# A change to a kernel

A Trainium2 kernel in raw Bass. Each change is traced through the code before it is run; then its result is given, and at the end why.

## The inputs

From the reference program:

~~~python
kernel_name = 'mk_conv_preact_d4_conv_nchw32_r2_b2d618'
~~~

The reference program's inputs, by name, type and shape:

~~~text
x: float32 [4, 32, 256, 256]
L0_conv_weight: float32 [32, 32, 3, 3]
L0_conv_bias: float32 [32]
L1_conv_weights1: float32 [32, 32, 32, 32]
L1_conv_weights2: float32 [32, 32, 32, 32]
L2_conv_conv_w: float32 [32, 32]
L2_conv_conv_b: float32 [32]
L3_conv_conv_w: float32 [1152, 201]
L3_conv_bn_gamma: float32 [1152]
L3_conv_bn_beta: float32 [1152]
L3_conv_bn_mean: float32 [1152]
L3_conv_bn_var: float32 [1152]
~~~

## The kernel

This version passes the check below. Parts that the changes do not touch are left out, as marked.

~~~python
import itertools
from contextlib import ExitStack
import concourse.bass as bass
from concourse import mybir
ALU = mybir.AluOpType
ACT = mybir.ActivationFunctionType
AX = mybir.AxisListType
F32 = mybir.dt.float32
BF16 = mybir.dt.bfloat16
F32R = mybir.dt.float32r
ds = bass.ds
B, C, H, W = 4, 32, 256, 256
P = 128
HO, WO = H // 2, W // 2
PW = WO + 2
IMG_N = (HO + 2) * PW
MODES = 32
RT = 4
NT = HO // RT
TILE = RT * WO
NPOOL = 5
KW = 52
TAPS3 = 9
FEAT = C * 3
EPS = 1e-5
NCH, CR = 8, 16
CN = CR * WO
L1PE = NT + 8 + 2
NPAIR = NT // 2
RP = 2 * RT
NBLK = HO // RP
UN = RT * PW
OUTS = [16 * (NT // 4 - (k > 1)) for k in range(4)]
ARENA = 27968
LINKS = 44
ADDS = 8 + 7
NADDS = ADDS * NPAIR
NTWO = 3 * NPAIR
MIX_AT = (0, 1, 2, 3, 8, 1, 0, 8, 2, 3, 8, 1, 4, 5, 6, 7)
MIX_DONE = (1, 0, 4, 2, 3, 7, 5, 6, 9, 8, 11, 10, 12, 14, 13, 15)
MIX_DVE = (1, 4, 7, 9, 11, 14)
MIX_POOL = (0, 2, 3, 5, 6, 8, 10, 12, 13, 15)
FR = RT + 1
FN = FR * PW
NSH = 6
MXR = 3 * 3 * 3 * WO
MXI = MXR // 3
NW5 = 15
FIRST = (18, 19, 23)
NORM_ACT, NORM_POOL = (0, 1, 2, 3, 5), (4, 6, 7)
NGN = len(NORM_ACT) + 1
EARLY = 32
AHEAD = 2
MAXV = 127.0
MAGIC = 12582912.0
MAX_ROWS = [(i, jj) for i in range(3) for jj in range(3)]
CST = {}
_n = 0
for _name, _w in (("ident", 128), ("group", 128), ("dftw", 2 * 64), ("dfth", 4 * 128), ("phase", 128),
                  ("idfth", 256), ("idftw", 128), ("dcmask", 128), ("edges", 9 * 25), ("twice", 2 * 128)):
    CST[_name] = (_n, _n + _w)
    _n += _w
CST_N = _n
def shifts(radius, m, n):
    found = [(d, 2 * d + m - n + radius) for d in (-1, 0, 1)]
    found = [(d, k) for d, k in found if 0 <= k <= 2 * radius]
    return found[0][0], found[0][1], len(found)
def pool_adds(k, n):
    return n if k == 0 else 8 + n - (n >= 3)
def pool_windows(parity):
    return [(i * H // NPOOL - parity + 1) // 2 for i in range(NPOOL)]
def build(nc, x, w0, b0, w2, w2t, b2, mixw, w3a, w3b, bn, cst, out):
    with ExitStack() as ctx:
        def sb(name, n, dt=F32):
            return ctx.enter_context(nc.sbuf_tensor(name, [P, n], dt))
        def sem(name):
            return ctx.enter_context(nc.semaphore(name))
# ... lines 78 to 87 left out
        bnst = sb("bnst", NT)
        small = sb("small", 288)
        psum = ctx.enter_context(nc.psum_tensor("psum", [P, 8, 512], F32))
        SMALL_BANK = 6
        bn_dram = nc.dram_tensor("bn_dram", (2, 9 * P), F32, kind="Internal").ap()
        mx_dram = nc.dram_tensor("mx_dram", (HO + 1, MXR), F32, kind="Internal").ap()
        grid = img[:, :].rearrange("p (r w) -> p r w", w=PW)
        def rows(r, n, c=1, w=WO):
            return grid[:, ds(r, n), c:c + w]
        def tile4(ap):
            return ap.rearrange("p (r w) -> p r w", w=WO)
        def cs(name, p0=0, p1=P):
            return consts[p0:p1, CST[name][0]:CST[name][1]]
        def wk(off, n, p0=0, p1=P):
            return work[p0:p1, off:off + n]
        used = [0]
        def col(n=1):
            used[0] += n
            assert used[0] <= 288
            return small[:, used[0] - n:used[0]]
# ... lines 108 to 111 left out
        mv, mom, ve, sd, rstd, tmp1, nmr, std = col(2), col(2), col(1), col(1), col(1), col(1), col(1), col(1)
# ... lines 113 to 115 left out
        sm2, sq2 = sums2[:, 0:17], sums2[:, 17:34]
        mq = col(1)
        small_sums = sums2.rearrange("p (s n) -> p s n", s=2)
# ... lines 119 to 122 left out
        def wkr(off, n):
            return workr[:, off:off + n]
# ... lines 125 to 135 left out
        CONV_BANKS = (6, 7, 0, 1)
# ... lines 137 to 145 left out
        win = wk(21616, 5 * HO)
# ... lines 147 to 158 left out
        third = wk(21104, TILE)
        unused = wk(22256, 4 * TILE)
        TERMS = ((3, (4, 5)), (1, (6, 7)), (0, (0, 2)), (2, (1, 3)))
        pairs = img[:, :].rearrange("p (t two w) -> p t two w", two=2, w=PW)
        def tap_parts(taps, radius, quads):
            ts = taps.rearrange("p (dy dx n o) -> p dy dx n o", dy=3, dx=3, n=4)
            for m2, m1, n2, n1 in itertools.product(range(2), repeat=4):
                if 2 * m2 + m1 in quads:
                    dy, ky, ny = shifts(radius, m1, n1)
                    dx, kx, nx = shifts(radius, m2, n2)
                    yield (ts[:, dy + 1:dy + 1 + ny, dx + 1:dx + 1 + nx, 2 * n2 + n1, :], slice(64 * m2 + 32 * m1, 64 * m2 + 32 * m1 + 32),
                           slice(ky, ky + 2 * ny - 1, 2), slice(kx, kx + 2 * nx - 1, 2))
        fsp = psum[:, 4:6, :].rearrange("p a n -> p (a n)")[:, 0:25 * C].rearrange("p (ky kx o) -> p ky kx o", ky=5, kx=5)
        def urow(t, i):
            return t[:, UN * i:UN * i + UN].rearrange("p (r w) -> p r w", w=PW)
        r_t = [wk(4 * 9 * PW * k, 4 * 9 * PW) for k in range(2)]
        a_t = [wk(9360 + 9 * PW * k, 9 * PW) for k in range(2)]
        b_t = [wk(11700 + 10 * PW * k, 10 * PW) for k in range(2)]
        gh = [wkr(14300 + 2 * FN * k, FN) for k in range(2)]
        gl = [wkr(14300 + 2 * FN * k + FN, FN) for k in range(2)]
        ys = [wkr(16900 + TILE * k, TILE) for k in range(2)]
        xp = [wkr(17924 + 2 * TILE * p, 2 * TILE) for p in range(2)]
        xs = [[xp[p][:, TILE * k:TILE * k + TILE] for k in range(2)] for p in range(2)]
        pd_t = [wk(19972 + 512 * k, 512) for k in range(6)]
        acc_t = [wk(23044 + 512 * k, 512) for k in range(4)]
# ... lines 184 to 199 left out
        s_conv0, s_xb, s_x1, s_sq0 = sem("s_conv0"), sem("s_xb"), sem("s_x1"), sem("s_sq0")
        s_gnin, s_gnps, s_ve, s_sd, s_rstd = sem("s_gnin"), sem("s_gnps"), sem("s_ve"), sem("s_sd"), sem("s_rstd")
# ... lines 202 to 205 left out
        s_inv, s_inva, s_invd, s_y1, s_x2 = sem("s_inv"), sem("s_inva"), sem("s_invd"), sem("s_y1"), sem("s_x2")
        s_pg, s_filt, s_fdiag, s_fsp, s_fbc, s_taps = (sem("s_pg"), sem("s_filt"), sem("s_fdiag"), sem("s_fsp"),
                                                       sem("s_fbc"), sem("s_taps"))
        s_conv2, s_x3, s_edge = sem("s_conv2"), sem("s_x3"), sem("s_edge")
        s_gn3, s_gn3p = sem("s_gn3"), sem("s_gn3p")
        s_mxp, s_mxr, s_mxz, s_mxd, s_mxe = sem("s_mxp"), sem("s_mxr"), sem("s_mxz"), sem("s_mxd"), sem("s_mxe")
        s_u, s_uh, s_ul, s_third, s_mid, s_sum2, s_sum1, s_clear, s_ones = (
            sem("s_u"), sem("s_uh"), sem("s_ul"), sem("s_third"), sem("s_mid"), sem("s_sum2"), sem("s_sum1"), sem("s_clear"), sem("s_ones"))
        s_ab3 = [sem(f"s_planes{k}") for k in range(2)]
        s_b0, s_gh, s_gl, s_shh, s_shl = (sem("s_shifted"), sem("s_gh"), sem("s_gl"), sem("s_shh"), sem("s_shl"))
        s_inr = [sem(f"s_inr{k}") for k in range(2)]
        s_odd = [sem(f"s_odd{k}") for k in range(2)]
        s_w5, s_parts, s_mxl = sem("s_w5"), sem("s_parts"), sem("s_mxl")
        s_half, s_fmax, s_two = sem("s_half"), sem("s_fmax"), sem("s_two")
        s_y3, s_pd, s_acc = sem("s_y3"), sem("s_pd"), sem("s_acc")
        s_out = [sem(f"s_out{k}") for k in range(4)]
        s_held, s_res, s_ident = sem("s_held"), sem("s_res"), sem("s_ident")
        def hold(eng, s, value):
            eng.wait_ge(s, value)
            eng.sem_inc(s_held, 1)
        V, A, G, T = nc.vector, nc.scalar, nc.gpsimd, nc.tensor
        sbk = psum[:, SMALL_BANK, :]
        class Chain:
            def __init__(self, eng, s, base):
                self.eng, self.s, self.base, self.n = eng, s, base, 0
            def __call__(self, ins):
                self.n += 1
                ins.then_inc(self.s, 1)
                self.eng.wait_ge(self.s, self.base + self.n)
        def load_maxima(eng, t8, p):
            eng.dma_start(xp[p][64:91, :].bitcast(F32).rearrange("p (r w) -> p r w", w=WO),
                          mx_dram.rearrange("r (n w) -> n r w", w=WO)[:, ds(t8, RP), :]).then_inc(s_odd[p], 16)
        def swapped(d, h):
            return psum[:, (0, 1, 7, 6)[2 * h + d], 256 * h:256 * h + 256]
        def normalised(b, e):
            if e in NORM_POOL:
                return s_gn3p, b * len(NORM_POOL) + NORM_POOL.index(e) + 1
            return s_gn3, b * NGN + NORM_ACT.index(e) + 2
        def weights_in(b, c):
            k = MIX_AT[c]
            return s_w[k], 16 * (b * MIX_AT.count(k) + MIX_AT[:c + 1].count(k))
        def product(c):
            w2o = wr[MIX_AT[c]].rearrange("p (o m) -> p o m", o=2)
            return w2o, w2o, spec[:, 512 * (c // 8):512 * (c // 8) + 512].unsqueeze(1).to_broadcast([P, 2, 512])
        block = ctx.enter_context(nc.Block())
        @block.sync
        def _(sp):
            sp.dma_start(bnc.rearrange("p (r n) -> p r n", n=TAPS3), bn.rearrange("r (p n) -> p r n", n=TAPS3)
                         ).then_inc(s_bnc, 16)
            for dst, src in ((consts[:, :], cst), (w0f, w0), (b0c, b0), (w2r[:, :], w2), (w2c[0:C, :], w2t), (b2c, b2),
                             (w3_raw[0][0:FEAT + TAPS3, :], w3a), (w3_raw[1][0:FEAT, :], w3b)):
                sp.dma_start(dst, src).then_inc(s_const, 16)
            sp.sem_inc(s_minmax, 2)
            sp.sem_inc(s_sums, 2)
# ... lines 260 to 268 left out
                def load_chunk(b, e):
                    sp.wait_ge(s_res, b * NT + (4 * e + 4))
                    sp.dma_start(rows(1 + CR * e, CR),
                                 x[b, :, CN * e:CN * (e + 1)].rearrange("p (r w) -> p r w", w=WO)
                                 ).then_inc(s_x[e], 16)
# ... lines 274 to 279 left out
                def load_weights(c):
                    k = MIX_AT[c]
                    sp.dma_start(wr[k], mixw[:, 1024 * c:1024 * c + 1024]).then_inc(s_w[k], 16)
# ... lines 283 to 291 left out
                def load_planes(u8, k):
                    n9 = ds(u8 * PW, 9 * PW)
                    sp.dma_start(a_t[k][0:32, :], img[0:32, n9]).then_inc(s_ab3[k], 16)
                    sp.dma_start(b_t[k][0:32, PW:10 * PW], img[32:64, n9]).then_inc(s_ab3[k], 16)
                    sp.dma_start(a_t[k][64:128, :], img[0:64, n9]).then_inc(s_ab3[k], 16)
                    sp.dma_start(a_t[k][32:64, :], img[64:96, n9]).then_inc(s_ab3[k], 16)
                    sp.dma_start(b_t[k][32:64, PW:10 * PW], img[96:128, n9]).then_inc(s_ab3[k], 16)
                    sp.dma_start(b_t[k][64:128, PW:10 * PW], img[64:128, n9]).then_inc(s_ab3[k], 16)
                def load_pixels(u8, k):
                    for q in range(4):
                        for n in range(4):
                            sp.dma_start(r_t[k][32 * n:32 * n + 32, 9 * PW * q:9 * PW * (q + 1)],
                                         img[32 * q:32 * q + 32, ds(u8 * PW, 9 * PW)]).then_inc(s_inr[k], 16)
                def store(n):
                    hold(sp, s_acc, b * NADDS + (n // 2 * ADDS + pool_adds(n % 2, 8) + 8))
                    sp.dma_start(out[b, :, TILE * n:TILE * n + TILE], acc_t[n % 4]).then_inc(s_out[n % 4], 16)
# ... lines 308 to 343 left out
            def bank(n):
                return psum[:, n, :]
            def image_row(r):
                return img[:, r * PW + 1:r * PW + 1 + WO]
# ... lines 348 to 354 left out
            def group_stats(b, g):
                pe.wait_ge(s_gnin, b * 3 + (g + 1))
                T.matmul(sbk[:, 0:2], cs("group"), mv, start=True, stop=True).then_inc(s_gnps, 1)
            def keep_clock(n, k):
                for _ in range(n):
                    T.matmul(bank(k), taps0[:, 0:P], taps0[:, 0:512], start=True, stop=True)
# ... lines 361 to 387 left out
                def across_rows(h):
                    pe.wait_ge(s_l1act, b * 22 + (18 + 4 * h))
                    pe.wait_ge(s_l1dve, b * 18 + 18)
                    for m1 in range(2):
                        for s in range(2):
                            mm = T.matmul(bank(h), hc[:, m1, s, :], av[:, m1, 16 * h:16 * h + 16, s, :],
                                          start=(m1 + s == 0), stop=(m1 + s == 2))
                    mm.then_inc(s_l1pe, 1)
# ... lines 396 to 418 left out
                def across_halves(i, h):
                    for d in range(2):
                        mm = T.matmul(swapped(d, h), cs("twice")[:, P * d:P * d + P],
                                      mixed[i][:, 256 * h:256 * h + 256], start=(i == 0), stop=(i == 1))
                    return mm
# ... lines 424 to 503 left out
                def features(j, v):
                    p, k = divmod(v, 2)
                    hi, lo = (t[k].rearrange("p (r w) -> p r w", w=PW)[:, 1:FR, 1:WO + 1] for t in (gh, gl))
                    pe.wait_ge(s_gl, b * NT + j * 4 + (v + 1))
                    pe.wait_ge(s_shh, b * (4 * NT) + j * 16 + (4 * v + 4))
                    pe.wait_ge(s_shl, b * (2 * NT) + j * 8 + (2 * v + 2))
                    return ((0, hi, P), (0, lo, P), (1, hi, P), (2, ys[k], P), (3, xs[p][k], 93))
                def product(m, n, terms, parts):
                    for i in parts:
                        wt, ft, kr = terms[i]
                        mm = T.matmul(bank(m % 6), w5[wt][0:kr, P * n:P * n + P], ft[0:kr], start=(i == 0), stop=(i == 4))
                    return mm
                def tile(j, v, first=False):
                    terms = features(j, v)
                    if v % 2 == 0:
                        pe.wait_ge(s_odd[v // 2], b * (16 * NT // 4) + j * 16 + 16)
                    for n in range(9):
                        m = 9 * v + n
                        if first and m == 5:
                            pe.wait_ge(s_mxz, b * 8 + 8)
                            pe.wait_ge(s_mxl, b * 4 + 4)
                        pe.wait_ge(s_pd, b * (9 * NT) + j * 36 + (m + 13))
                        product(m, n, terms, range(5)).then_inc(s_y3, 1)
# ... lines 527 to 533 left out
        def _(act):
# ... lines 535 to 553 left out
            def root(b, g):
                act.wait_ge(s_ve, b * 3 + (g + 1))
                A.activation(sd, ve, ACT.Sqrt, scale=-1.0).then_inc(s_sd, 1)
            for b in range(B):
# ... lines 558 to 560 left out
                def to_grid(e):
                    act.wait_ge(s_x[e], b * 16 + 16)
                    if e >= 2:
                        act.wait_ge(s_q, b * (NCH + 1) + (e - 1))
                    A.activation(tile4(ybuf[e % 2]), rows(1 + CR * e, CR), ACT.Identity,
                                 bias=o0[:, b:b + 1], scale=a0[:, b:b + 1]).then_inc(s_y, 1)
                def add_bias(e):
                    chunk = rows(1 + CR * e, CR)
                    A.activation(chunk, chunk, ACT.Identity, bias=b0c, scale=1.0).then_inc(s_xb, 1)
                def squares0(e):
                    act.wait_ge(s_x1, b * NT + (4 * e + 8))
                    if b + e:
                        act.wait_ge(s_sq0, b * NCH + e)
                    A.activation(tile4(sqjunk), rows(1 + CR * e, CR), ACT.Square, accum_out=sq2[:, 8 + e:9 + e]).then_inc(s_sq0, 1)
                for e in range(3):
                    to_grid(e)
# ... lines 577 to 582 left out
                with act.Fori(0, NT // 4) as j:
                    for k in range(2):
                        act.wait_ge(s_l1pe, b * L1PE + j * 4 + (2 * k + 1))
                        A.copy(xt.rearrange("p (m r) -> p m r", r=HO)[:, :, ds(j * (4 * RT) + 2 * RT * k, RT)],
                               psum[:, 2 + 2 * k, :].rearrange("p (r m) -> p m r", r=RT)).then_inc(s_l1act, 1)
                for g, turn in ((0, 1), (2, 3), (4, 5), (5, 7), (6, 8), (7, 9)):
                    act.wait_ge(s_l1pe, b * L1PE + (NT + turn))
                    at = 2048 * (g // 2 % 2) + 1024 * (g // 4) + 512 * (g % 2)
                    A.copy(dft_a[:, at:at + 512], psum[:, 2 + g % 4, :]).then_inc(s_l1act, 1)
                    if g == 0:
                        root(b, 0)
                act.wait_ge(s_l1pe, b * L1PE + (NT + 9))
                for half in range(2):
                    p0 = 64 * half
                    A.copy(gsp[p0:p0 + 64, :, 64 - p0:128 - p0], zero[p0:p0 + 64, :].unsqueeze(1).to_broadcast([64, HO, 64])
                           ).then_inc(s_gz, 1)
                act.wait_ge(s_gz, b * 2 + 2)
                for g in range(16):
                    act.wait_ge(s_inv, b * 16 + (g + 1))
                    A.copy(gsp[0:64, :, 0:64].rearrange("p r (m o) -> p o m r", m=2)[:, 2 * g:2 * g + 2, :, :],
                           psum[0:64, 2 + g % 4, :].rearrange("p (o m r) -> p o m r", o=2, m=2)).then_inc(s_inva, 1)
                def sums1(n, t0, tiles):
                    act.wait_ge(s_x2, b * NT + (t0 + tiles))
                    src = rows(RT * t0 + 1, RT * tiles)
                    dst = unused[:, 0:TILE * tiles].rearrange("p (r w) -> p r w", w=WO)
                    act.wait_ge(s_sum1, b * 18 + (2 * n + 1))
                    A.activation(dst, src, ACT.Identity, accum_out=sm2[:, n + 7:n + 8]).then_inc(s_sum1, 1)
                    act.wait_ge(s_sum1, b * 18 + (2 * n + 2))
                    A.activation(dst, src, ACT.Square, accum_out=sq2[:, n + 7:n + 8]).then_inc(s_sum1, 1)
                for n in range(7):
                    sums1(n, 4 * n, 4)
                for n in range(2):
                    sums1(7 + n, 28 + 2 * n, 2)
                root(b, 1)
                def high2(j, p, free=True):
                    for h in range(2):
                        act.wait_ge(s_u, b * (4 * NBLK) + j * 8 + (4 * p + 2 * h + 2))
                        if free:
                            act.wait_ge(s_conv2, b * (4 * NBLK) + j * 8 + (4 * p + 2 * h - 6))
                        half = slice(2 * UN * h, 2 * UN * h + 2 * UN)
                        A.activation(uh[p][:, half], ut[p][:, half], ACT.Identity, scale=(0.5 if h == 0 else 1.0)
                                     ).then_inc(s_uh, 1)
                def copy_third(j, p):
                    blk = 2 * j + p
                    act.wait_ge(s_conv2, b * (4 * NBLK) + (4 * blk + 2))
                    act.wait_ge(s_mid, b * (2 * NBLK) + (2 * blk + 4))
                    A.copy(third, psum[:, 6 + p, :]).then_inc(s_third, 1)
                def squares(blk):
                    act.wait_ge(s_edge, b * NBLK + (blk + 1))
                    act.wait_ge(s_sum2, b * (2 * NBLK) + 2 * blk + 1)
                    A.activation(unused[:, 0:2 * TILE].rearrange("p (r w) -> p r w", w=WO), rows(8 * blk + 1, RP), ACT.Square,
                                 accum_out=sq2[:, blk:blk + 1]).then_inc(s_sum2, 2)
                def sums(j, p):
                    blk = 2 * j + p
                    act.wait_ge(s_edge, b * NBLK + (blk + 1))
                    r8 = rows(8 * blk + 1, RP)
                    act.wait_ge(s_sum2, b * (2 * NBLK) + 2 * blk + 1)
                    A.activation(unused[:, 0:2 * TILE].rearrange("p (r w) -> p r w", w=WO), r8, ACT.Identity,
                                 accum_out=sm2[:, ds(blk, 1)]).then_inc(s_sum2, 1)
                    act.wait_ge(s_sum2, b * (2 * NBLK) + 2 * blk + 2)
                    A.activation(unused[:, 0:2 * TILE].rearrange("p (r w) -> p r w", w=WO), r8, ACT.Square,
                                 accum_out=sq2[:, ds(blk, 1)]).then_inc(s_sum2, 1)
                act.wait_ge(s_x2, b * NT + NT)
                high2(0, 0, free=False)
                act.wait_ge(s_fsp, b + 1)
                act.wait_ge(s_clear, b + 1)
                for dst, q, ky, kx in tap_parts(taps2[:, 0:9 * P], 2, (2, 3)):
                    A.activation(dst[q], fsp[q, ky, kx, :], ACT.Identity, scale=rstd[q, :]).then_inc(s_fbc, 1)
                high2(0, 1, free=False)
                copy_third(0, 0)
# ... lines 653 to 671 left out
                def normalise(r0, n):
                    A.activation(rows(r0, n), rows(r0, n), ACT.Identity, bias=nmr, scale=rstd).then_inc(s_gn3, 1)
                def record(mq, r1):
                    for v in (0, 2):
                        A.copy(mzq[0:r1, v, :, 1:3, :], mq[0:r1]).then_inc(s_mxz, 1)
                        A.copy(mzq[0:r1, v, :, 0, 1:WO], mq[0:r1, :, 1, 0:WO - 1]).then_inc(s_mxz, 1)
                def write_record(r0, r1, turn):
                    act.wait_ge(s_mxz, b * 8 + 4 * turn)
                    act.wait_ge(s_mxl, b * 4 + 2 * turn)
                    act.wait_ge(s_guard, b * 3 + 3)
                    act.dma_start(mx_dram[r0:r1, MXI:MXR], mz[r0:r1, :].bitcast(F32)).then_inc(s_mxd, 16)
                    act.dma_start(mx_dram[r0 + 1:r1 + 1, 0:MXI], mz[r0:r1, MXI:2 * MXI].bitcast(F32)).then_inc(s_mxd, 16)
                def shifted(j, p, k):
                    act.wait_ge(s_ab3[p], b * (96 * (NPAIR // 2)) + j * 96 + 96)
                    act.wait_ge(s_gl, b * NT + j * 4 + (2 * p + k))
                    at = RT * k * PW
                    A.copy(fps[0:64, :], b_t[p][0:64, at:at + FN]).then_inc(s_b0, 1)
                    A.copy(fps[64:128, :], b_t[p][64:128, PW + at - 1:PW + at - 1 + FN]).then_inc(s_b0, 1)
                def high(j, p, k, free=True):
                    act.wait_ge(s_fmax, b * NT + j * 4 + (2 * p + k + 1))
                    if free:
                        act.wait_ge(s_y3, b * (9 * NT) + j * 36 + (18 * p + 9 * k - 9))
                    A.copy(gh[k], fps).then_inc(s_gh, 1)
                def sides(t):
                    g = t.bitcast(F32).rearrange("p (r w) -> p r w", w=PW)
                    return g[32:64, 1:FR, 0:WO], g[96:128, 0:RT, 1:WO + 1]
                def side_high(j, p, k):
                    act.wait_ge(s_gh, b * NT + j * 4 + (2 * p + k + 1))
                    left, up = sides(gh[k])
                    for dst in (xs[p][k], ys[k]):
                        A.copy(tile4(dst[0:32, :]), left).then_inc(s_shh, 1)
                        A.copy(tile4(dst[32:64, :]), up).then_inc(s_shh, 1)
                def side_low(j, p, k):
                    act.wait_ge(s_gl, b * NT + j * 4 + (2 * p + k + 1))
                    left, up = sides(gl[k])
                    A.copy(tile4(ys[k][64:96, :]), left).then_inc(s_shl, 1)
                    A.copy(tile4(ys[k][96:128, :]), up).then_inc(s_shl, 1)
                def restore(j, v):
                    act.wait_ge(s_out[v % 4], b * OUTS[v % 4] + j * 16 + (16 * (v // 4) + 1))
                    A.activation(tile4(acc_t[v % 4]), rows(j * (4 * RT) + (v * RT + 1), RT),
                                 ACT.Identity, bias=mom[:, 0:1], scale=std).then_inc(s_res, 1)
# ... lines 713 to 756 left out
        def _(pool):
# ... lines 758 to 766 left out
            G.memset(img[:, :], 0.0).then_inc(s_fill, 1)
            pool.wait_ge(s_bnd, 16)
            pool.dma_start(scale_row, bn_dram[0:1, :].to_broadcast([P, 9 * P])).then_inc(s_bnrow, 16)
            pool.dma_start(w3_raw[0][105:106, :], bn_dram[1:2, :]).then_inc(s_tail, 16)
            pool.wait_ge(s_const, 16 * 8)
            pool.wait_ge(s_bnrow, 16)
            for f, kr in ((0, FEAT + TAPS3), (1, FEAT)):
                G.tensor_tensor(w3_raw[f][0:kr, :], w3_raw[f][0:kr, :], scale_row[0:kr, :], ALU.mult).then_inc(s_w3, 1)
            def assemble():
# ... lines 776 to 785 left out
                for v, src in enumerate((hi[0], hi[0], lo[0])):
                    pool.dma_start(w5[3][64 + v:64 + 3 * TAPS3:3, :].bitcast(F32), src[96:96 + TAPS3, :].bitcast(F32)
                                   ).then_inc(s_w5, 16)
            pool.wait_ge(s_tail, 16)
            for f, kr in ((0, FEAT + TAPS3 + 1), (1, FEAT)):
                pool.wait_ge(s_parts, f + 1)
                G.tensor_tensor(w3_lo[f][0:kr, :], w3_raw[f][0:kr, :], w3_hi[f][0:kr, :].bitcast(F32), ALU.subtract
                                ).then_inc(s_w3, 1)
            pool.wait_ge(s_w3, 4)
            assemble()
            for b in range(B):
                for c in MIX_POOL:
                    pool.wait_ge(s_spec, b * 2 + (c // 8 + 1))
                    pool.wait_ge(*weights_in(b, c))
                    G.tensor_tensor(*product(c), ALU.mult).then_inc(s_prod, 1)
                def transform(j, p):
                    e0, e1 = (pairs[:, ds(j * 8 + (4 * p + d), RT), 0, :] for d in range(2))
                    o0, o1 = (pairs[:, ds(j * 8 + (4 * p + d), RT), 1, :] for d in range(2))
                    for i, (x0, x1, op) in enumerate(((o0, e1, ALU.add), (e1, o0, ALU.subtract),
                                                      (e0, e1, ALU.subtract), (o1, o0, ALU.subtract))):
                        if i % 2 == 0:
                            hold(pool, s_ul, b * (2 * NBLK) + j * 4 + (2 * p + i // 2 + 1))
                        G.tensor_tensor(urow(ut[p], i), x0, x1, op).then_inc(s_u, 1)
                hold(pool, s_x2, b * NT + 5)
                G.memset(taps2[:, 0:9 * P], 0.0).then_inc(s_clear, 1)
                for p in range(2):
                    transform(0, p)
                hold(pool, s_x2, b * NT + NT)
                with pool.Fori(1, NBLK // 2) as j:
                    for p in range(2):
                        transform(j, p)
                hold(pool, s_rstd, b + 1)
                for e in NORM_POOL:
                    G.tensor_scalar(rows(1 + CR * e, CR), rows(1 + CR * e, CR), rstd, nmr, ALU.mult, ALU.add).then_inc(s_gn3p, 1)
                with pool.Fori(0, NT // 4) as j:
                    for v in range(4):
                        p, k = divmod(v, 2)
                        for n in range(1, 9):
                            if k == 1 and n == 3:
                                continue
                            if n == 1:
                                pool.wait_ge(s_two, b * NTWO + j * 6 + (3 * p + k + 4))
                                pool.wait_ge(s_res, b * NT + j * 4 + (NT + v + 1))
                            else:
                                if k == 1 and n == 4:
                                    pool.wait_ge(s_two, b * NTWO + j * 6 + (3 * p + 6))
                                else:
                                    pool.wait_ge(s_pd, b * (9 * NT) + j * 36 + (9 * v + n + 19))
                                pool.wait_ge(s_acc, b * NADDS + j * (2 * ADDS) + (p * ADDS + pool_adds(k, n) + 7))
                            G.tensor_tensor(acc_t[v], acc_t[v], pd_t[(9 * v + n) % 6], ALU.add).then_inc(s_acc, 1)
                for v in (2, 3):
                    pool.wait_ge(s_acc, b * NADDS + (NADDS - ADDS + pool_adds(v % 2, 8) + 8))
                    pool.dma_start(out[b, :, (NT - 4 + v) * TILE:(NT - 3 + v) * TILE], acc_t[v]).then_inc(s_tail, 16)
        @block.vector
        def _(v):
# ... lines 841 to 847 left out
            def rsqrt(link, r, var, root, t):
                link(V.reciprocal(r, root))
                link(V.tensor_tensor(t, r, r, ALU.mult))
                link(V.tensor_tensor(t, t, var, ALU.mult))
                link(V.tensor_scalar(t, t, -0.5, 1.5, ALU.mult, ALU.add))
                link(V.tensor_tensor(r, r, t, ALU.mult))
# ... lines 854 to 873 left out
            def by_batch(ap):
                return ap.rearrange("p (b i) -> p b i", i=4)
            pre(V.tensor_reduce(tmp4, by_batch(mx), AX.X, ALU.max))
            pre(V.tensor_reduce(tmp5, by_batch(mn), AX.X, ALU.min))
            pre(V.tensor_reduce(st8[:, 0:4], by_batch(sm), AX.X, ALU.add))
            V.tensor_reduce(st8[:, 4:8], by_batch(sq), AX.X, ALU.add).then_inc(s_mom0, 1)
            v.wait_ge(s_mom0ps, 1)
            pre(V.tensor_copy(mu0, sbk[:, 0:4]))
# ... lines 882 to 890 left out
            pre(V.tensor_reduce(amax2[:, 0:1], tmp4, AX.X, ALU.max))
            V.tensor_reduce(amax2[:, 1:2], w0f, AX.X, ALU.max, apply_absolute_value=True).then_inc(s_amax, 1)
            v.wait_ge(s_amaxps, 1)
            pre(V.tensor_reduce(tmp1[0:2, :], sbk[0:2, 128:256], AX.X, ALU.max))
# ... lines 895 to 906 left out
            pre(V.tensor_scalar(w0f, w0f, -MAXV, MAGIC, ALU.max, ALU.add))
            pre(V.tensor_scalar(w0q[:, :], w0f, MAGIC, None, ALU.subtract))
            wq = w0q[:, :].rearrange("p (ky kx o) -> p ky kx o", ky=3, kx=3)
            for dst, q, ky, kx in tap_parts(taps0[:, :], 1, range(4)):
                ins = V.tensor_copy(dst[q], wq[q, ky, kx, :])
            pre(ins)
            V.memset(sm2[:, 16:17], 0.0)
            pre(V.memset(sq2[:, 16:17], EPS * HO * WO))
            v.wait_ge(s_mx0, 16)
            for b in range(B):
                link = Chain(v, s_link, b * LINKS)
                def norm_start(g):
                    if g == 0:
                        link(V.tensor_reduce(mv[:, 0:1], bnst[:, 0:NT], AX.X, ALU.add))
                        v.wait_ge(s_sq0, b * NCH + NCH)
                        V.tensor_reduce(mv[:, 1:2], sq2[:, 8:17], AX.X, ALU.add).then_inc(s_gnin, 1)
                    else:
                        V.tensor_reduce(mv, small_sums[:, :, (7 if g == 1 else 0):17], AX.X, ALU.add).then_inc(s_gnin, 1)
                def norm_var(g):
                    v.wait_ge(s_gnps, b * 3 + (g + 1))
                    link(V.tensor_copy(mom, sbk[:, 0:2]))
                    link(V.scalar_tensor_tensor(out=tmp1, in0=mom[:, 0:1], scalar=mom[:, 0:1], in1=mom[:, 1:2],
                                                op0=ALU.mult, op1=ALU.subtract))
                    V.tensor_scalar(ve, tmp1, 4.0, -4.0 * EPS, ALU.mult, ALU.min).then_inc(s_ve, 1)
                def norm_root(g):
                    v.wait_ge(s_sd, b * 3 + (g + 1))
                    link(V.reciprocal(nmr, sd))
                    link(V.scalar_tensor_tensor(out=tmp1, in0=nmr, scalar=nmr[:, 0:1], in1=ve, op0=ALU.mult, op1=ALU.mult))
                    link(V.scalar_tensor_tensor(out=rstd, in0=tmp1, scalar=3.0, in1=nmr, op0=ALU.add, op1=ALU.mult))
                def group_norm(g):
                    norm_start(g)
                    norm_var(g)
                    norm_root(g)
                V.memset(qgrid[:, (HO + 1 if b else 0):HO + 2:HO + 1, :], 0.0)
                V.memset(qgrid[:, (1 + AHEAD * CR if b else 1):HO + 1, 0:PW:PW - 1], 0.0)
                def quantise(e, b=b):
                    v.wait_ge(s_y, b * NCH + (e + 1))
                    V.tensor_scalar(ybuf[e % 2], ybuf[e % 2], MAXV, -MAXV, ALU.min, ALU.max).then_inc(s_clip, 1)
                    v.wait_ge(s_clip, b * NCH + (e + 1))
                    V.tensor_scalar(qgrid[:, 1 + CR * e:1 + CR * (e + 1), 1:WO + 1], tile4(ybuf[e % 2]),
                                    MAGIC, MAGIC, ALU.add, ALU.subtract).then_inc(s_q, 1)
                for e in range(AHEAD if b else 0, 3):
                    quantise(e)
                for e in range(NCH):
                    v.wait_ge(s_xb, b * NCH + (e + 1))
                    for n in range(4 * e, 4 * e + 4):
                        r = rows(n * RT + 1, RT)
                        v.wait_ge(s_conv0, b * NT + (n + 1))
                        V.scalar_tensor_tensor(out=r, in0=tile4(psum[:, CONV_BANKS[n % 4], :]), scalar=cscale, in1=r,
                                               op0=ALU.mult, op1=ALU.add, accum_out=bnst[:, n:n + 1]).then_inc(s_x1, 1)
                    if e + 3 < NCH:
                        quantise(e + 3)
# ... lines 959 to 962 left out
                with v.Fori(0, NT // 4) as j:
                    for k in range(2):
                        v.wait_ge(s_l1pe, b * L1PE + j * 4 + (2 * k + 2))
                        V.tensor_copy(xt.rearrange("p (m r) -> p m r", r=HO)[:, :, ds(j * (4 * RT) + (2 * RT * k + RT), RT)],
                                      psum[:, 3 + 2 * k, :].rearrange("p (r m) -> p m r", r=RT)).then_inc(s_l1dve, 1)
                def spectrum_rows(g, turn):
                    v.wait_ge(s_l1pe, b * L1PE + (NT + turn))
                    at = 2048 * (g // 2) + 512
                    V.tensor_copy(dft_a[:, at:at + 512], psum[:, 2 + g, :]).then_inc(s_l1dve, 1)
# ... lines 972 to 981 left out
                def spectrum(h):
                    v.wait_ge(s_l1pe, b * L1PE + (NT + 6 + 4 * h))
                    sp3 = spec[:, 512 * h:512 * h + 512].rearrange("p (l c) -> p c l", c=16)
                    link(V.tensor_tensor(sp3, psum[:, h, :].rearrange("p (c l) -> p c l", l=MODES),
                                         rrow[:, 16 * h:16 * h + 16].unsqueeze(2).to_broadcast([P, 16, MODES]), ALU.mult))
                    V.tensor_tensor(sp3[:, :, 0], sp3[:, :, 0], rrow[:, C + 16 * h:C + 16 * h + 16], ALU.subtract
                                    ).then_inc(s_spec, 1)
                for n, c in enumerate(MIX_DONE):
# ... lines 990 to 998 left out
                    V.tensor_reduce(mixed[c // 8][:, 64 * (c % 8):64 * (c % 8) + 64],
                                    wr[MIX_AT[c]].rearrange("p (n i) -> p n i", i=16), AX.X, ALU.add).then_inc(s_mix, 1)
                v.wait_ge(s_dup, b * 2 + 2)
                for d in range(2):
# ... lines 1003 to 1005 left out
                            swapped(d, h).rearrange("p (o l) -> p o l", l=MODES).unsqueeze(2)
                            .to_broadcast([P, 8, 4, MODES]),
                            cs("phase").rearrange("p (v l) -> p v l", v=4).unsqueeze(1).to_broadcast([P, 8, 4, MODES]),
                            ALU.mult).then_inc(s_ost, 1)
                v.wait_ge(s_gz, b * 2 + 2)
                for g in range(16):
                    v.wait_ge(s_inv, b * 16 + (g + 1))
                    V.tensor_copy(gsp[64:128, :, 64:128].rearrange("p r (m o) -> p o m r", m=2)[:, 2 * g:2 * g + 2, :, :],
                                  psum[64:128, 2 + g % 4, :].rearrange("p (o m r) -> p o m r", o=2, m=2)
                                  ).then_inc(s_invd, 1)
                even, odd = pool_windows(0), pool_windows(1)
                wins = win.rearrange("p (l r) -> p l r", r=HO)
                def add_wave(j, k):
                    r = rows(j * (8 * RT) + (k * RT + 1), RT)
                    v.wait_ge(s_y1, b * NT + (j * 8 + (k + 1)))
                    V.tensor_tensor(r, tile4(psum[:, 2 + k % 4, :]), r, ALU.add).then_inc(s_x2, 1)
                def pool_width(j, l):
                    v.wait_ge(s_x2, b * NT + (j * 8 + 8))
                    return V.tensor_reduce(win[:, ds(j * 32 + HO * l, 32)],
                                           grid[:, ds(j * 32 + 1, 32), 1 + even[l]:1 + odd[l] + KW // 2], AX.X, ALU.add)
                for k in range(8):
                    add_wave(0, k)
                with v.Fori(1, NT // 8) as j:
                    for k in range(8):
                        add_wave(j, k)
                        if 1 <= k <= 5:
                            pool_width(j - 1, k - 1)
                for l in range(5):
                    ins = pool_width(3, l)
                link(ins)
                v.wait_ge(s_sum1, b * 18 + 19)
                norm_start(1)
                for m2, c0 in enumerate((odd[1] + KW // 2, odd[1])):
                    half = slice(64 * m2, 64 * m2 + 64)
                    step = odd[3] - odd[1]
                    ins = V.tensor_tensor(wins[half, 1:4:2, :], wins[half, 1:4:2, :],
                                          grid[half, 1:HO + 1, 1 + c0:2 + c0 + step:step].rearrange("p r l -> p l r"), ALU.add)
                link(ins)
                def pool_height(q, kk, h0):
                    return V.tensor_reduce(p25[q, 5 * kk:5 * kk + 5], wins[q, :, h0:h0 + KW // 2], AX.X, ALU.add)
                for kk in (0, 2, 4):
                    pool_height(slice(0, P), kk, even[kk])
                norm_var(1)
                for kk in (1, 3):
                    for q in range(4):
                        ins = pool_height(slice(32 * q, 32 * q + 32), kk, (even, odd)[q % 2][kk])
                link(ins)
                link(V.tensor_scalar(mq, mom[:, 0:1], 0.25, None, ALU.mult))
                link(V.tensor_scalar(p25, p25, 1.0 / (KW * KW), mq, ALU.mult, ALU.subtract))
# ... lines 1055 to 1057 left out
                def low2(j, p, halves=(0, 1)):
                    for h in halves:
                        hi, lo, t = (x[p][:, 2 * UN * h:2 * UN * h + 2 * UN] for x in (uh, ul, ut))
                        v.wait_ge(s_uh, b * (2 * NBLK) + (4 * j + 2 * p + h + 1))
                        if h == 0:
                            V.scalar_tensor_tensor(out=lo, in0=t, scalar=0.5, in1=hi.bitcast(F32),
                                                   op0=ALU.mult, op1=ALU.subtract).then_inc(s_ul, 1)
                        else:
                            V.tensor_tensor(lo, t, hi.bitcast(F32), ALU.subtract).then_inc(s_ul, 1)
# ... lines 1067 to 1084 left out
                def split_taps(k):
                    link(V.tensor_copy(hi[k], raw[k]))
                    V.tensor_tensor(lo[k], raw[k], hi[k].bitcast(F32), ALU.subtract).then_inc(s_taps, 1)
# ... lines 1088 to 1147 left out
                def record_low(mq, r1, turn):
                    v.wait_ge(s_mxz, b * 8 + 4 * turn)
                    V.tensor_tensor(mzq[0:r1, 1, :, 1:3, :], mq[0:r1], mzq[0:r1, 0, :, 1:3, :].bitcast(F32), ALU.subtract
                                    ).then_inc(s_mxl, 1)
                    V.tensor_tensor(mzq[0:r1, 1, :, 0, 1:WO], mq[0:r1, :, 1, 0:WO - 1],
                                    mzq[0:r1, 0, :, 0, 1:WO].bitcast(F32), ALU.subtract).then_inc(s_mxl, 1)
                def front(j, p, k, step):
                    base = b * NT + j * 4 + 2 * p + k
                    at = RT * k * PW
                    if step == 0:
                        v.wait_ge(s_b0, b * (2 * NT) + j * 8 + (4 * p + 2 * k + 2))
                        V.tensor_tensor(fps, fps, b_t[p][:, PW + at:PW + at + FN], ALU.max).then_inc(s_half, 1)
                    if step == 1:
                        v.wait_ge(s_half, base + 1)
                        V.tensor_tensor(fps, fps, a_t[p][:, at:at + FN], ALU.max).then_inc(s_fmax, 1)
                    if step == 2:
                        v.wait_ge(s_gh, base + 1)
                        V.tensor_tensor(gl[k], fps, gh[k].bitcast(F32), ALU.subtract).then_inc(s_gl, 1)
# ... lines 1166 to 1226 left out
def _tables():
    import numpy as np
    t = np.zeros((P, CST_N), np.float64)
    def put(name, a):
        t[0:a.shape[0], CST[name][0]:CST[name][1]] = a
# ... lines 1232 to 1243 left out
    m2 = np.arange(2)[:, None]
    c, s = np.cos(w * m2 * l) / (H * W), np.sin(w * m2 * l) / (H * W)
    even = np.stack([c, -s], 1).reshape(-1)
    odd = np.stack([-s, -c], 1).reshape(-1)
    put("phase", np.concatenate([np.tile(even, (64, 1)), np.tile(odd, (64, 1))]))
# ... lines 1249 to 1251 left out
    put("idftw", np.tile(np.concatenate([np.cos(a), np.sin(a)]), (2, 1)))
# ... lines 1253 to 1258 left out
    last = {0: (4,), 1: (3, 4)}
# ... lines 1260 to 1277 left out
def kernel(x, L0_conv_weight, L0_conv_bias, L1_conv_weights1, L1_conv_weights2, L2_conv_conv_w, L2_conv_conv_b,
# ... lines 1279 to 1282 left out
    def tiled(a, n):
        return np.tile(np.asarray(a), n)
    xj = np.asarray(x).reshape(B, C, HO, 2, WO, 2).transpose(0, 5, 3, 1, 2, 4).reshape(B, P, HO * WO)
    w0 = np.tile(np.asarray(L0_conv_weight).transpose(1, 2, 3, 0).reshape(C, 9 * C), (4, 1))
    w2 = np.tile(np.asarray(L2_conv_conv_w).transpose(1, 0), (4, 4))
    w2t = np.tile(np.asarray(L2_conv_conv_w), (1, 4))
    b0 = np.tile(np.asarray(L0_conv_bias).reshape(C, 1), (4, 1))
    b2 = np.tile(np.asarray(L2_conv_conv_b).reshape(C, 1), (4, 1))
    mw = np.concatenate([np.asarray(L1_conv_weights1), np.asarray(L1_conv_weights2)], 2)
    mw = mw.reshape(2, 16, 2, 16, 2 * MODES, MODES).transpose(2, 4, 0, 3, 5, 1).reshape(P, 16 * C * MODES)
    def columns(a):
        return a.reshape(a.shape[0], C, TAPS3, 2, 2).transpose(0, 2, 4, 3, 1).reshape(a.shape[0], -1)
# ... lines 1295 to 1299 left out
    ins = {"x": xj, "w0": w0, "b0": b0, "w2": w2, "w2t": w2t, "b2": b2, "mixw": mw, "w3a": w3[rows_a], "w3b": w3[rows_b],
           "bn": bn, "cst": _tables()}
    nc = bacc.Bacc("TRN2", target_bir_lowering=False, num_devices=1)
    arrays, args = {}, []
    for name, a in ins.items():
        a = np.ascontiguousarray(a)
        arrays[f"in_{name}"] = a
        args.append(nc.dram_tensor(f"in_{name}", a.shape, mybir.dt.from_np(a.dtype), kind="ExternalInput").ap())
    args.append(nc.dram_tensor("out_x", (B, P, HO * WO), F32, kind="ExternalOutput").ap())
# ... lines 1309 to 1312 left out
~~~

## The check

Each version is built for the chip and then run in the instruction-level simulator with its race detector on. The run must end, and the outputs must be finite and agree with the reference within bounds. A version can fail by a data race, a semaphore race, a deadlock, NaN or inf, wrong values, a read of memory that it has not written, or a refusal by the build. The simulator fills memory that was never written with NaN and refuses most reads of bytes that still belong to an earlier tile.

## Change 1, to the kernel above

~~~diff
--- before.py
+++ after.py
@@ -32,7 +32,7 @@
 UN = RT * PW
 OUTS = [16 * (NT // 4 - (k > 1)) for k in range(4)]
 ARENA = 27968
-LINKS = 44
+LINKS = 45
 ADDS = 8 + 7
 NADDS = ADDS * NPAIR
 NTWO = 3 * NPAIR
@@ -49,6 +49,8 @@
 FIRST = (18, 19, 23)
 NORM_ACT, NORM_POOL = (0, 1, 2, 3, 5), (4, 6, 7)
 NGN = len(NORM_ACT) + 1
+WAVES = ((0, 8), (8, 8), (16, 8), (24, 4))
+HALF = 13
 EARLY = 32
 AHEAD = 2
 MAXV = 127.0
@@ -168,6 +170,9 @@
                     dx, kx, nx = shifts(radius, m2, n2)
                     yield (ts[:, dy + 1:dy + 1 + ny, dx + 1:dx + 1 + nx, 2 * n2 + n1, :], slice(64 * m2 + 32 * m1, 64 * m2 + 32 * m1 + 32),
                            slice(ky, ky + 2 * ny - 1, 2), slice(kx, kx + 2 * nx - 1, 2))
+        folded = [wk(at, 32 * w).rearrange("p (r w) -> p r w", w=w) for at, w in (
+            (21104, HALF), (25888, HALF + 1), (26336, HALF), (26752, HALF + 1), (27200, HALF))]
+        odd_folds = wk(25888, 2 * 864).rearrange("p (l x) -> p l x", l=2)[:, :, 0:32 * (HALF + 1)].rearrange("p l (r w) -> p l r w", w=HALF + 1)
         fsp = psum[:, 4:6, :].rearrange("p a n -> p (a n)")[:, 0:25 * C].rearrange("p (ky kx o) -> p ky kx o", ky=5, kx=5)
         def urow(t, i):
             return t[:, UN * i:UN * i + UN].rearrange("p (r w) -> p r w", w=PW)
@@ -216,6 +221,7 @@
         s_inr = [sem(f"s_inr{k}") for k in range(2)]
         s_odd = [sem(f"s_odd{k}") for k in range(2)]
         s_w5, s_parts, s_mxl = sem("s_w5"), sem("s_parts"), sem("s_mxl")
+        s_fold, s_side, s_unfold = sem("s_fold"), sem("s_side"), sem("s_unfold")
         s_half, s_fmax, s_two = sem("s_half"), sem("s_fmax"), sem("s_two")
         s_y3, s_pd, s_acc = sem("s_y3"), sem("s_pd"), sem("s_acc")
         s_out = [sem(f"s_out{k}") for k in range(4)]
@@ -605,12 +611,22 @@
                     act.wait_ge(s_x2, b * NT + (t0 + tiles))
                     src = rows(RT * t0 + 1, RT * tiles)
                     dst = unused[:, 0:TILE * tiles].rearrange("p (r w) -> p r w", w=WO)
-                    act.wait_ge(s_sum1, b * 18 + (2 * n + 1))
-                    A.activation(dst, src, ACT.Identity, accum_out=sm2[:, n + 7:n + 8]).then_inc(s_sum1, 1)
-                    act.wait_ge(s_sum1, b * 18 + (2 * n + 2))
+                    act.wait_ge(s_sum1, b * 9 + (n + 1))
                     A.activation(dst, src, ACT.Square, accum_out=sq2[:, n + 7:n + 8]).then_inc(s_sum1, 1)
+                even, odd = pool_windows(0), pool_windows(1)
+                def side_columns(g):
+                    t0, tiles = WAVES[g]
+                    n, step = RT * tiles, odd[3] - odd[1]
+                    if g:
+                        act.wait_ge(s_unfold, b * 20 + (5 * g - 1))
+                    for p0, p1, at, slot in ((0, P, even[1] + 2 * HALF - 2, HALF - 1), (0, 64, odd[1] + KW // 2, HALF), (64, P, odd[1], HALF)):
+                        A.copy(odd_folds[p0:p1, :, 0:n, slot],
+                               grid[p0:p1, RT * t0 + 1:RT * t0 + 1 + n, 1 + at:2 + at + step:step].rearrange("p r l -> p l r")
+                               ).then_inc(s_side, 1)
                 for n in range(7):
                     sums1(n, 4 * n, 4)
+                    if n % 2 or n == 6:
+                        side_columns(n // 2)
                 for n in range(2):
                     sums1(7 + n, 28 + 2 * n, 2)
                 root(b, 1)
@@ -806,8 +822,18 @@
                         if i % 2 == 0:
                             hold(pool, s_ul, b * (2 * NBLK) + j * 4 + (2 * p + i // 2 + 1))
                         G.tensor_tensor(urow(ut[p], i), x0, x1, op).then_inc(s_u, 1)
+                even, odd = pool_windows(0), pool_windows(1)
                 hold(pool, s_x2, b * NT + 5)
                 G.memset(taps2[:, 0:9 * P], 0.0).then_inc(s_clear, 1)
+                for g, (t0, tiles) in enumerate(WAVES):
+                    r0, n = RT * t0 + 1, RT * tiles
+                    hold(pool, s_x2, b * NT + t0 + tiles)
+                    for l in range(5):
+                        w = HALF - l % 2
+                        if g:
+                            hold(pool, s_unfold, b * 20 + (5 * g - 5 + l + 1))
+                        left, right = (grid[:, r0:r0 + n, 1 + at:1 + at + w] for at in (even[l], even[l] + w))
+                        G.tensor_tensor(folded[l][:, 0:n, 0:w], left, right, ALU.add).then_inc(s_fold, 1)
                 for p in range(2):
                     transform(0, p)
                 hold(pool, s_x2, b * NT + NT)
@@ -916,12 +942,13 @@
             for b in range(B):
                 link = Chain(v, s_link, b * LINKS)
                 def norm_start(g):
-                    if g == 0:
+                    if g < 2:
                         link(V.tensor_reduce(mv[:, 0:1], bnst[:, 0:NT], AX.X, ALU.add))
-                        v.wait_ge(s_sq0, b * NCH + NCH)
-                        V.tensor_reduce(mv[:, 1:2], sq2[:, 8:17], AX.X, ALU.add).then_inc(s_gnin, 1)
+                        if g == 0:
+                            v.wait_ge(s_sq0, b * NCH + NCH)
+                        V.tensor_reduce(mv[:, 1:2], sq2[:, 8 - g:17], AX.X, ALU.add).then_inc(s_gnin, 1)
                     else:
-                        V.tensor_reduce(mv, small_sums[:, :, (7 if g == 1 else 0):17], AX.X, ALU.add).then_inc(s_gnin, 1)
+                        V.tensor_reduce(mv, small_sums, AX.X, ALU.add).then_inc(s_gnin, 1)
                 def norm_var(g):
                     v.wait_ge(s_gnps, b * 3 + (g + 1))
                     link(V.tensor_copy(mom, sbk[:, 0:2]))
@@ -1015,31 +1042,39 @@
                                   ).then_inc(s_invd, 1)
                 even, odd = pool_windows(0), pool_windows(1)
                 wins = win.rearrange("p (l r) -> p l r", r=HO)
-                def add_wave(j, k):
-                    r = rows(j * (8 * RT) + (k * RT + 1), RT)
-                    v.wait_ge(s_y1, b * NT + (j * 8 + (k + 1)))
-                    V.tensor_tensor(r, tile4(psum[:, 2 + k % 4, :]), r, ALU.add).then_inc(s_x2, 1)
-                def pool_width(j, l):
-                    v.wait_ge(s_x2, b * NT + (j * 8 + 8))
-                    return V.tensor_reduce(win[:, ds(j * 32 + HO * l, 32)],
-                                           grid[:, ds(j * 32 + 1, 32), 1 + even[l]:1 + odd[l] + KW // 2], AX.X, ALU.add)
-                for k in range(8):
-                    add_wave(0, k)
-                with v.Fori(1, NT // 8) as j:
-                    for k in range(8):
-                        add_wave(j, k)
-                        if 1 <= k <= 5:
-                            pool_width(j - 1, k - 1)
+                def add_wave(t):
+                    r = rows(RT * t + 1, RT)
+                    v.wait_ge(s_y1, b * NT + (t + 1))
+                    V.scalar_tensor_tensor(out=r, in0=tile4(psum[:, 2 + t % 4, :]), scalar=1.0, in1=r, op0=ALU.mult, op1=ALU.add,
+                                           accum_out=bnst[:, t:t + 1]).then_inc(s_x2, 1)
+                def unfold(g, l):
+                    t0, tiles = WAVES[g]
+                    if l % 2:
+                        v.wait_ge(s_side, b * 12 + (3 * g + 3))
+                    v.wait_ge(s_fold, b * 20 + (5 * g + l + 1))
+                    V.tensor_reduce(wins[:, l, RT * t0:RT * (t0 + tiles)], folded[l][:, 0:RT * tiles, :], AX.X, ALU.add
+                                    ).then_inc(s_unfold, 1)
+                for t in range(NT):
+                    add_wave(t)
+                    for g in range(3):
+                        if 0 <= t - 10 - 8 * g < 5:
+                            unfold(g, t - 10 - 8 * g)
+                    if t == NT - 1:
+                        for l in range(5):
+                            unfold(3, l)
+                tail = RT * 28
+                v.wait_ge(s_x2, b * NT + NT)
                 for l in range(5):
-                    ins = pool_width(3, l)
+                    ins = V.tensor_reduce(wins[:, l, tail:HO], grid[:, tail + 1:HO + 1, 1 + even[l]:1 + odd[l] + KW // 2], AX.X, ALU.add)
                 link(ins)
-                v.wait_ge(s_sum1, b * 18 + 19)
+                v.wait_ge(s_sum1, b * 9 + 10)
                 norm_start(1)
                 for m2, c0 in enumerate((odd[1] + KW // 2, odd[1])):
                     half = slice(64 * m2, 64 * m2 + 64)
                     step = odd[3] - odd[1]
-                    ins = V.tensor_tensor(wins[half, 1:4:2, :], wins[half, 1:4:2, :],
-                                          grid[half, 1:HO + 1, 1 + c0:2 + c0 + step:step].rearrange("p r l -> p l r"), ALU.add)
+                    ins = V.tensor_tensor(wins[half, 1:4:2, tail:HO], wins[half, 1:4:2, tail:HO],
+                                          grid[half, tail + 1:HO + 1, 1 + c0:2 + c0 + step:step].rearrange("p r l -> p l r"), ALU.add)
+                v.wait_ge(s_unfold, b * 20 + 20)
                 link(ins)
                 def pool_height(q, kk, h0):
                     return V.tensor_reduce(p25[q, 5 * kk:5 * kk + 5], wins[q, :, h0:h0 + KW // 2], AX.X, ALU.add)
~~~

### Trace

1. Diff in order.
 - LINKS 44→45; new WAVES=((0,8),(8,8),(16,8),(24,4)), HALF=13.
 - `folded[0..4]` in `work` at 21104, 25888, 26336, 26752, 27200, widths 13/14/13/14/13, 32 rows each; `odd_folds` is a second view over 25888.
 - Three new semaphores: s_fold, s_side, s_unfold.
 - ScalarE: `sums1` loses its Identity sum; s_sum1 goes from 18 to 9 per batch; `side_columns` is added.
 - GpSimd: four waves of five folding adds ahead of `transform(0, p)`.
 - VectorE: `norm_start(1)` takes its sum from bnst; `add_wave` becomes scalar_tensor_tensor with accum_out and is unrolled; `unfold` replaces most of `pool_width`; a tail of rows 112..127 stays.

2. Addresses. folded[0] ends at 21104+416=21520, below `win` at 21616. folded[1] ends at 26336, [2] at 26752, [3] at 27200, [4] at 27616, below ARENA 27968. `unused` spans 22256..24304, so the ScalarE squares miss every fold. `odd_folds` has l stride 864, and 25888+864=26752, which is folded[3]. Both views name the same bytes with row width 14. The arena allocation does not grow.

3. Do the windows add up? Starts i*256//5 are 0,51,102,153,204, so even = 0,26,51,77,102 and odd = 0,25,51,76,102. The old common range even[l]..odd[l]+26 is 26 columns for l=0,2,4 and 25 for l=1,3. Even l: w=13, left and right halves, 26 columns. Odd l: w=12, covering 26..49 for l=1. The leftover column is 50 = even[1]+2*13-2, and step 51 gives 101 = 77+24 for l=3. Slot 12 takes it. Slot 13 takes 51/102 on partitions 0..63 and 25/76 on 64..127, the same columns as the tensor_tensor's `c0` pair. Every one of the 14 slots is written before the reduce, so no NaN enters.

4. Rows. Wave 0 covers grid rows 1..32 into wins columns 0..31; wave 3 covers t0=24, 16 rows, columns 96..111; tail=112. The tail reduce covers 112..127 and the edge-column add is restricted to `tail:HO`, so slot-13 columns are not counted twice.

5. Can the handshake deadlock? VectorE at t=10 waits s_fold ≥1; GpSimd needs s_x2 ≥8, already reached by t=7. At t=11 it needs s_side ≥3; ScalarE issues `side_columns(0)` after sums1(1), which needs s_x2 ≥8. Middle: at t=19 unfold(1,1) needs s_side 6; ScalarE waits s_unfold 4, met by t=13, and s_x2 16, met at t=15. GpSimd fold (1,l) waits unfold count l+1, met in turn. Last: at t=31 unfold(3,l) needs s_fold 16+l, gated by s_x2 28 and unfold 11+l, all issued by t=30. Side 3 follows sums1(6), which needs 28. No cycle appears. Per batch the totals are 20, 12 and 20, matching the bases b*20, b*12, b*20.

6. Are folded buffers reused safely? GpSimd rewrites folded[l] only after unfold(g-1,l) increments on completion. ScalarE waits 5g-1, which includes l=1 and l=3 of wave g-1. GpSimd and ScalarE write disjoint slots in the same rows. The two odd waits in `unfold` cover both producers. For b>0 and g=0 there is no s_unfold wait, but both producers pass s_x2 thresholds of the new batch, and VectorE executes `v.wait_ge(s_unfold, b * 20 + 20)` before any of those increments. Ordered.

7. Does anything later overwrite grid rows still being read? GpSimd and ScalarE reads finish before s_fold and s_side, on which VectorE waits through unfold(3,*). Writers of the new grid come after s_x2 of those rows and the later normalisation, past that wait on VectorE. ScalarE's own reads are signalled the same way.

8. s_sum1. The old first wait is 1 and the old VectorE wait is b*18+19, so one starting increment exists. New: waits n+1 for n=0..8, nine increments, VectorE waits b*9+10. That closes exactly, and squares over the shared junk buffer still wait for their predecessor.

9. Statistics. Old: small_sums columns 7..16 for both halves. New: mv[:,0] is the sum of bnst[0:32], one accum_out per tile, and mv[:,1] is sq2[:, 7:17], including the EPS column 16. `sq2[:, 8 - g:17]` is 8 for g=0 and 7 for g=1. sm2 column 16 was zero, so nothing is lost. bnst is read after `v.wait_ge(s_x2, b * NT + NT)`, which closes the accumulator's same-engine read-after-write; the Trainium skill's vector-engine page says the pipeline drain alone would not. The in-place form, PSUM in0 and SBUF in1, is one PSUM tensor input, as VectorE allows. sq2 columns 7..15 are complete by the s_sum1 wait.

10. Do the sm2 columns 7..15 become unwritten for g=2? The printed `sums` writes `sm2[:, ds(blk, 1)]`. For blocks taken by `squares` the matching sum is in left-out lines. The old g=2 needed that column as the current block's sum too, so its writer must already exist.

11. Chain count. norm_start(1) adds one link, all other link calls remain, so 45 per batch is right. The wait on s_unfold sits between the last tensor_tensor and `link(ins)`, so pool_height reads wins only after all unfolds and the tail add.

12. Engine legality. GpSimd adds touch SBUF only; ScalarE copies have matching [p,2,n] shapes and start at partition 0 or 64; reduces are [p,n,w] to [p,n]. PSUM bank 2+t%4 equals the old 2+k%4, still released through s_x2.

13. What else lives at 21104..21520 and 25888..27616 during the waves? `third` is written by ScalarE only in copy_third, after s_conv2 and s_mid, later than VectorE's s_unfold wait. r_t, xp, pd_t and acc_t end at 25092. The placements of ut, uh, ul, gsp and the taps are in left-out lines, so no conflict can be shown. `transform(0, p)` writes ut after GpSimd's folds without waiting for unfold(3,*), which would matter only if ut lay there.

14. Forecast: no printed line yields a fault. The riskiest access is the shared row of folded[1]/folded[3] written by two engines and reused across waves, closed by `act.wait_ge(s_unfold, b * 20 + (5 * g - 1))` together with the s_side and s_fold waits in `unfold`. What remains is an unseen unordered overlap in the arena, which would be a race. A pass is expected.

Verdict before the run: it passes the check (chance of passing: 77 in 100).

### Result

The version passed the check. It also gave the right result on a Trainium2 chip.

## Why change 1 passed

A near version failed with a data race:

~~~text
RaceCondition: Serialization hazard (Pool instruction with Q7 core 4 writing SBUF partitions 64-79 then Pool instruction with Q7 core 0 writing SBUF partitions 64-79): the earlier instruction is Pool instruction #42 and engine Pool is only synchronized with Pool instructions through #41 when the current instruction issues; two Q7 cores both reading, or both writing, the same 16 SBUF partitions at the same time can corrupt data and hang the Pool engine (seen on trn2 hardware). Make the Pool engine wait for the earlier instruction's completion before it issues the current one.
Earlier instruction:
[cut]
~~~

From that version to this one (the hunks that bear on the fault; 2 others are left out):

~~~diff
--- before.py
+++ after.py
@@ -612,6 +614,18 @@
                     act.wait_ge(s_sum1, b * 9 + (n + 1))
                     A.activation(dst, src, ACT.Square, accum_out=sq2[:, n + 7:n + 8]).then_inc(s_sum1, 1)
+                even, odd = pool_windows(0), pool_windows(1)
+                def side_columns(g):
+                    t0, tiles = WAVES[g]
+                    n, step = RT * tiles, odd[3] - odd[1]
+                    if g:
+                        act.wait_ge(s_unfold, b * 20 + (5 * g - 1))
+                    for p0, p1, at, slot in ((0, P, even[1] + 2 * HALF - 2, HALF - 1), (0, 64, odd[1] + KW // 2, HALF), (64, P, odd[1], HALF)):
+                        A.copy(odd_folds[p0:p1, :, 0:n, slot],
+                               grid[p0:p1, RT * t0 + 1:RT * t0 + 1 + n, 1 + at:2 + at + step:step].rearrange("p r l -> p l r")
+                               ).then_inc(s_side, 1)
                 for n in range(7):
                     sums1(n, 4 * n, 4)
+                    if n % 2 or n == 6:
+                        side_columns(n // 2)
                 for n in range(2):
                     sums1(7 + n, 28 + 2 * n, 2)
@@ -815,11 +829,4 @@
                     r0, n = RT * t0 + 1, RT * tiles
                     hold(pool, s_x2, b * NT + t0 + tiles)
-                    if g:
-                        hold(pool, s_unfold, b * 20 + (5 * g - 1))
-                    for m2, c0 in enumerate((odd[1] + KW // 2, odd[1])):
-                        half = slice(64 * m2, 64 * m2 + 64)
-                        last, more = (grid[half, r0:r0 + n, 1 + at:2 + at + odd[3] - odd[1]:odd[3] - odd[1]].rearrange("p r l -> p l r")
-                                      for at in (even[1] + 2 * HALF - 2, c0))
-                        G.tensor_tensor(folded[half, 1:4:2, 0:n, HALF - 1], last, more, ALU.add).then_inc(s_side, 1)
                     for l in range(5):
                         w = HALF - l % 2
@@ -1044,7 +1051,7 @@
                     t0, tiles = WAVES[g]
                     if l % 2:
-                        v.wait_ge(s_side, b * 8 + (2 * g + 2))
+                        v.wait_ge(s_side, b * 12 + (3 * g + 3))
                     v.wait_ge(s_fold, b * 20 + (5 * g + l + 1))
-                    V.tensor_reduce(wins[:, l, RT * t0:RT * (t0 + tiles)], folded[:, l, 0:RT * tiles, :], AX.X, ALU.add
+                    V.tensor_reduce(wins[:, l, RT * t0:RT * (t0 + tiles)], folded[l][:, 0:RT * tiles, :], AX.X, ALU.add
                                     ).then_inc(s_unfold, 1)
                 for t in range(NT):
~~~

It holds because every new Pool add in the passing version covers all partitions from start 0: `G.tensor_tensor(folded[l][:, 0:n, 0:w], left, right, ALU.add)`. Core k then writes the same 16 partitions as in the neighbouring full-height Pool instructions, which also start at 0.

The near version put the side columns on Pool. It looped over `half = slice(64 * m2, 64 * m2 + 64)` and wrote `folded[half, 1:4:2, 0:n, HALF - 1]`. For m2=1 the operand starts at partition 64, so core 0 writes 64-79. In a start-0, 128-partition instruction core 4 writes them. The message names exactly these cores and partitions.

The GPSIMD skill page agrees that consecutive Pool instructions are no barrier between cores.

The earlier instruction is cut off. It is likely `G.memset(taps2[:, 0:9 * P], 0.0)`, the first such neighbour in program order.

The passing version moves the partition-split work to ScalarE, `A.copy(odd_folds[p0:p1, :, 0:n, slot]`, and VectorE waits for three copies per wave on s_side.

The trace in hindsight. The forecast was right. Steps 3, 5 and 6 carried it: slots 12 and 13 filled by ScalarE, wave waits that meet, and reuse held by `5 * g - 1`, which covers l=1 and l=3. Recounts agree: 20, 12 and 20 increments per batch, nine on s_sum1, one link added in the printed lines (44 to 45), folded[4] ending at 27616.

The trace missed the risk that the near run exposes. Step 12 checked Pool only for memory ("touch SBUF only"), not for start partitions against neighbouring Pool instructions, and step 14 named another access as riskiest.

Step 8's starting increment was inferred from the old counts. Steps 10 and 13 leaned on left-out lines. Step 13 also gives only where pd_t and its neighbours end; it does not say that pd_t[2] and pd_t[3], at 20996..22020, overlap folded[0]. The simulator pass settles the doubts about sm2 and arena overlap for the checked run; the separate chip run gave the right result.

To carry over. When partition-split work is added to Pool, compare each operand's start partition with those of neighbouring Pool instructions: a write starting at 64 after a start-0 full-height write gives partitions 64-79 to another Q7 core, and needs a completion wait or an explicit drain between them.
